# A change to a kernel

A Trainium2 kernel in raw Bass. Each change is traced through the code before it is run; then its result is given, and at the end why.

## The inputs

The reference program's inputs, by name, type and shape:

~~~text
x: float32 [32, 56, 128]
ctx_1024: float32 [32, 1500, 128]
mask_BxS2_bk0: bool [32, 1500]
L0_attn_in_proj_w: float32 [512, 128]
L0_attn_A_log: float32 [256, 16]
L0_attn_B_mat: float32 [256, 16]
L0_attn_C_mat: float32 [256, 16]
L0_attn_out_proj_w: float32 [128, 256]
L0_attn_ln_w: float32 [128]
L0_attn_ln_b: float32 [128]
L0_xattn_ln_x_g: float32 [128]
L0_xattn_ln_x_b: float32 [128]
L0_xattn_ln_l_g: float32 [128]
L0_xattn_ln_l_b: float32 [128]
L0_xattn_q_gamma: float32 [64]
L0_xattn_k_gamma: float32 [64]
L0_xattn_W_q: float32 [128, 128]
L0_xattn_W_kv: float32 [128, 256]
L0_xattn_W_out: float32 [128, 128]
L0_xattn_b_out: float32 [128]
L0_ffn_router_w: float32 [8, 128]
L0_ffn_w1: float32 [128, 1024]
L0_ffn_w2: float32 [1024, 128]
L1_attn_norm_scale: float32 [128]
L1_attn_in_proj_w: float32 [128, 512]
L1_attn_in_proj_b: float32 [512]
L1_attn_out_proj_w: float32 [256, 128]
L1_attn_out_proj_b: float32 [128]
L1_attn_dt_in_w: float32 [256, 64]
L1_attn_dt_in_b: float32 [64]
L1_attn_dt_out_w: float32 [64, 256]
L1_attn_dt_out_b: float32 [256]
L1_attn_b_proj_w: float32 [256, 16]
L1_attn_b_proj_b: float32 [16]
L1_attn_c_proj_w: float32 [256, 16]
L1_attn_c_proj_b: float32 [16]
L1_attn_conv_kernel: float32 [4, 256]
L1_attn_conv_bias: float32 [256]
L1_attn_a_log: float32 [256, 16]
L1_attn_d: float32 [256]
L1_attn_dt_bias: float32 [256]
L1_xattn_Wq: float32 [128, 128]
L1_xattn_bq: float32 [128]
L1_xattn_Wkv: float32 [128, 256]
L1_xattn_bkv: float32 [256]
L1_xattn_Wp: float32 [128, 128]
L1_xattn_bp: float32 [128]
L1_ffn_gate_weight: float32 [8, 128]
L1_ffn_e_score_correction_bias: float32 [8]
L1_ffn_gate_proj: float32 [8, 64, 128]
L1_ffn_up_proj: float32 [8, 64, 128]
L1_ffn_down_proj: float32 [8, 128, 64]
~~~

## The kernel

This version passes the check below. Parts that the changes do not touch are left out, as marked.

~~~python
from contextlib import ExitStack, contextmanager
import numpy as np
import concourse.bass as bass
from concourse import mybir
ALU = mybir.AluOpType
ACT = mybir.ActivationFunctionType
F32 = mybir.dt.float32
BF16 = mybir.dt.bfloat16
U8 = mybir.dt.uint8
AX = mybir.AxisListType.X
RMAX = bass.bass_isa.ReduceOp.max
P = 128
B, L, D = 32, 56, 128
T = B * L
T2 = 2 * L
NT = T // T2
NC = 4
CH = T // NC
BC = B // NC
TPC = NT // NC
# ... lines 21 to 23 left out
KP = 125
KT = S2 // KP
NX0 = 4
NX = 8
E = 8
NEG = -(2.0 ** 100)
# ... lines 30 to 66 left out
    core.lent = []
# ... lines 68 to 71 left out
    core.lent = None
# ... lines 73 to 75 left out
def over(ap, shape):
    return ap.broadcast_to(shape)
def stage_constants(core):
    nc = core.nc
    core.ident = core.sb("ident", [P, P])
    core.ones = core.sb("ones", [P, P])
    core.eps_ln = core.sb("eps_ln", [P, 1])
    core.eps_rms = core.sb("eps_rms", [P, 1])
    core.selector = core.sb("selector", [96, 32, P], BF16)
    core.x_tm = core.sb("x_tm", [T2, NT, D])
    core.xT = core.sb("xT", [D, T])
    zeroed, loaded = core.sem("const_zeroed"), core.sem("const_loaded")
    with nc.Block() as block:
        @block.gpsimd
        def _(pool):
            pool.memset(core.ident[:, :], 0.0).then_inc(zeroed, 1)
# ... lines 92 to 102 left out
def stage_norm(core, name, project=None, factor=1.0, rms=False, gain=None, shift=None,
# ... lines 104 to 108 left out
    with scope(core, name) as (sb, psum):
# ... lines 110 to 112 left out
        keep = core.x_tm if residual else sb("keep", [T2, NT, D])
# ... lines 114 to 118 left out
        with nc.Block() as block:
# ... lines 120 to 134 left out
            def _(ve):
                def statistics(c):
                    tiles = slice(c * TPC, (c + 1) * TPC)
                    if project:
                        ve.wait_ge(projected.sem, projected(c + 1))
                        ve.scalar_tensor_tensor(z[:, tiles, :], core.x_tm[:, tiles, :], factor,
                                                y[0:T2, c, :].rearrange("p (r d) -> p r d", d=D),
                                                ALU.mult, ALU.add).then_inc(added.sem, 1)
# ... lines 143 to 150 left out
                    if rms:
# ... lines 152 to 154 left out
                        ve.tensor_tensor(mv[:, tiles, 1], mv[:, tiles, 1], offset[:, tiles], ALU.add).then_inc(squared.sem, 1)
# ... lines 156 to 162 left out
                def take(c):
                    if ready and c == 0:
                        ve.wait_ge(*ready)
                    ve.wait_ge(turned.sem, turned(c + 1))
                    if gain is None:
                        ve.tensor_copy(outT(c)[0], outT(c)[1](xt[:, c, 0:CH]))
                    elif shift is None:
                        ve.tensor_scalar(outT(c)[0], outT(c)[1](xt[:, c, 0:CH]), gain, None, ALU.mult)
                    else:
                        ve.tensor_scalar(outT(c)[0], outT(c)[1](xt[:, c, 0:CH]), gain, shift, ALU.mult, ALU.add)
# ... lines 173 to 180 left out
            def _(act):
                eps = core.eps_rms if rms else core.eps_ln
                for c in range(NC + 1):
                    if c < NC:
# ... lines 185 to 189 left out
                        act.activation(std[:, tiles], mv[:, tiles, 1], ACT.Sqrt, bias=eps[0:T2, :]).then_inc(roots.sem, 1)
                    if c:
                        act.wait_ge(scales.sem, scales(2 * c))
                        for n in range((c - 1) * TPC, c * TPC):
                            last = act.activation(keep[:, n, :], z[:, n, :], ACT.Identity,
                                                  bias=offset[:, n:n + 1], scale=rstd[:, n:n + 1])
# ... lines 196 to 203 left out
            if final:
                @block.sync
                def _(sp):
                    rows = core.out.rearrange("b t d -> (b t) d").rearrange("(n p) d -> p n d", p=T2)
                    for c in range(NC):
                        tiles = slice(c * TPC, (c + 1) * TPC)
                        sp.wait_ge(normed.sem, normed(c + 1))
                        sp.dma_start(rows[:, tiles, :], keep[:, tiles, :]).then_inc(kept.sem, 16)
# ... lines 212 to 226 left out
TC = 4
# ... lines 228 to 233 left out
def stage_scan(core):
    nc, d = core.nc, core.dram
    with scope(core, "l0s") as (sb, psum):
# ... lines 237 to 243 left out
        sb2, _ = scan_scope.enter_context(scope(core, "l0r"))
# ... lines 245 to 269 left out
        with scan_scope, scope(core, "l0rp") as (_, psum2):
# ... lines 271 to 279 left out
            with nc.Block() as block:
# ... lines 281 to 291 left out
                def _(pe):
                    pe.wait_ge(loads2, 64)
                    for k in range(2):
                        pe.transpose(pu[:, 0, k * NG:(k + 1) * NG], c_gp[:, k, :], core.ident[0:NG, 0:NG]).then_inc(turned, 1)
                @block.scalar
                def _(act):
                    act.wait_ge(turned, 2)
                    act.activation(cA[:, 0, :], pu[:, 0, 0:NG], ACT.Copy, scale=0.5).then_inc(got, 1)
                    act.activation(cA[:, 1, :], pu[:, 0, NG:2 * NG], ACT.Exp).then_inc(got, 1)
                @block.vector
                def _(ve):
                    ve.wait_ge(loads2, 64)
                    ve.tensor_reduce(spread[:, :], core.ident[:, :].rearrange("p (q c) -> p c q", q=P // RB), AX,
                                     ALU.add).then_inc(spreads, 1)
                    ve.wait_ge(spreads, 1)
                    ve.tensor_copy(core.selector[:, :, :], over(spread[0:96, :].unsqueeze(2), [96, 32, P]))
                    for h in range(2):
                        ve.tensor_tensor(eb[:, h, :, :, :].rearrange("p j i s -> p (j i) s"),
                                         over(spread[:, :].unsqueeze(2), [P, RB, DS]),
                                         over(bcol[:, h, :].unsqueeze(1), [P, RB, DS]), ALU.mult)
# ... lines 312 to 314 left out
                    ve.tensor_reduce(a_col[:, :], cA[:, 1, :], AX, ALU.min, negate=True)
# ... lines 316 to 327 left out
            with nc.Block() as block:
                @block.tensor
                def _(pe):
# ... lines 331 to 353 left out
                    def sums(c):
# ... lines 355 to 362 left out
                        if c >= half_way:
                            pe.matmul(py[:, :], core.ident[:, :], yT[:, :, pair_of_chunks(c), :], start=True, stop=False)
# ... lines 365 to 393 left out
                def _(act):
                    def keep(k):
                        h, q, bank = projection(k)
                        act.wait_ge(x_made, k + 1)
                        to = (xs if k < 8 else gate)[:, h].rearrange("p a b -> p (a b)")[:, q * CH:(q + 1) * CH]
                        act.activation(to, bank, ACT.Copy if k < 8 else ACT.Silu).then_inc(x_kept, 1)
                    def fill(c):
# ... lines 401 to 403 left out
                        for w in range(WAVES):
                            half, j0 = wave(w)
                            for gl in range(4):
# ... lines 407 to 409 left out
                                act.activation(u[:, c % RC, :, :, at:at + 2 * B].rearrange("p t r x -> p (t r) x"),
                                               pu[:, n % NPU, :].rearrange("p (a x) -> p a x", x=2 * B),
                                               ACT.Copy).then_inc(filled, 1)
                    for k in range(4):
                        keep(k)
                    fill(0)
                    for k in range(4, 8):
                        keep(k)
                    fill(1)
                    fill(2)
                    for k in range(8, 16):
                        keep(k)
                    for c in range(NCH):
                        if c < half_way:
                            act.wait_ge(y_made, c + 1)
                            act.activation(yT[:, :, pair_of_chunks(c), :],
                                           py[:, :].rearrange("p (h r x) -> p h r x", h=2, r=2), ACT.Copy).then_inc(y_taken, 1)
# ... lines 427 to 429 left out
                def _(ve):
                    def state(c, i, r):
                        return u[:, c % RC, TC - 1 - i if r else i, r, :]
                    def gated(c):
                        ve.wait_ge(y_made, c + 1)
                        for half in range(2):
                            of = slice(half * 2 * TC * B, (half + 1) * 2 * TC * B)
                            to = gT[:, half, :].rearrange("p (b c t) -> p c t b", t=TC, b=B)[:, pair_of_chunks(c)]
                            ve.tensor_tensor(to, py[:, of].rearrange("p (r t b) -> p r t b", r=2, t=TC),
                                             gate[:, half, pair_of_chunks(c), :].rearrange("p r (t b) -> p r t b", b=B),
                                             ALU.mult).then_inc(y_gated, 1)
                    for c in range(NCH):
# ... lines 442 to 444 left out
                        for i in range(TC):
                            t = c * TC + i
                            for r in range(2):
                                if t:
                                    ve.wait_ge(step_done, scanned(t - 1) + r - 1)
                                    prev = state(c, i - 1, r) if i else state(c - 1, TC - 1, r)
                                    ve.scalar_tensor_tensor(state(c, i, r), prev, a_col[:, :], state(c, i, r), ALU.mult,
                                                            ALU.add).then_inc(step_done, 1)
# ... lines 453 to 465 left out
HB, DH = 2, 64
QR = HB * L
# ... lines 468 to 471 left out
def stage_attention(core):
    nc, d = core.nc, core.dram
    with scope(core, "b") as (sb, psum):
        mk = sb("mk", [D, D])
        mv_ext = sb("mv_ext", [D, HB, VW])
        qw = sb("qw", [D, B, QR])
# ... lines 478 to 482 left out
        negmask = sb("negmask", [P, KT, KP], BF16)
        onehot = sb("onehot", [P, B, QR], BF16)
        xc = sb("xc", [KP, NX0, KT, D])
        loads = [core.sem(f"b_load{x}") for x in range(NX)]
        stage_latents(core, mk, mv_ext, qw, latS, vl, wout, bout, negmask, onehot, xc, loads)
        with scope(core, "bm") as (sb2, _):
            att = sb2("att", [P, B, DH])
            with scope(core, "bl") as (sb3, psum3):
                stage_context(core, sb3, psum3, mk, mv_ext, qw, latS, vl, att, negmask, onehot, xc, loads)
            heads_to_features(core, "bh", att, aT, None, bout)
        def project(pe, n, out):
            return pe.matmul(out, aT[:, n * T2:(n + 1) * T2], wout[:, :], start=True, stop=True)
        stage_norm(core, "bn", project=project, outT=by_batch(core.xT))
def context_in(core):
    return core.dram["ctx_1024"].rearrange("b (p k) f -> b p k f", k=KT)
def stage_latents(core, mk, mv_ext, qw, latS, vl, wout, bout, negmask, onehot, xc, ctx_loads):
    nc, d = core.nc, core.dram
    with scope(core, "bq") as (sb, psum):
        w = sb("w", [D, 3, D])
        lng = sb("lng", [D, 4])
        gam = sb("gam", [P, 2])
        lT = sb("lT", [D, B, LP])
        mask8 = sb("mask8", [B, S2], U8)
        loads = core.sem("bq_loads")
        def load(sp):
            sp.dma_start(lng[:, :], d["L0_xattn_ln"]).then_inc(loads, 16)
            sp.dma_start(w[:, 0, :], d["L0_xattn_W_q"]).then_inc(loads, 16)
            sp.dma_start(w[:, 1:3, :], d["L0_xattn_W_kv"].rearrange("i (k o) -> i k o", k=2)).then_inc(loads, 16)
            for h in range(HB):
                for m, name in enumerate(("L0_xattn_q_gamma", "L0_xattn_k_gamma")):
                    sp.dma_start(gam[h * DH:(h + 1) * DH, m:m + 1], d[name].rearrange("(p a) -> p a", a=1)).then_inc(loads, 16)
            sp.dma_start(wout[:, :], d["L0_xattn_W_out"]).then_inc(loads, 16)
            sp.dma_start(bout[:, :], d["L0_xattn_b_out"].partition_broadcast(T2)).then_inc(loads, 16)
            sp.dma_start(mask8[:, :], d["mask_BxS2_bk0"]).then_inc(loads, 16)
            for n in range(NX0):
# ... lines 518 to 523 stand in the diff
                   beside={"sync": load, "gpsimd": zeros}, ready=(loads, ALL))
        with scope(core, "bw") as (sb2, psum2):
            gw = sb2("gw", [D, 2, D])
            bias = sb2("bias", [D, D])
            negmean = sb2("negmean", [D, D])
            mkT = sb2("mkT", [P, D])
            qk = sb2("qk", [P, NT, 4, DH])
            sq = sb2("sq", [P, 2, TPC, 4, DH])
            ss = sb2("ss", [P, NT, 4])
# ... lines 533 to 538 stand in the diff
            widened = [core.sem(f"bw_widened{h}") for h in range(HB)]
            latted = [core.sem(f"bw_latted{h}") for h in range(HB)]
            QB = 3
            def wide_out(c, h):
                return qw[:, c * BC:(c + 1) * BC, h * L:(h + 1) * L], ps[:, 6 + h, 0:CH].rearrange("p (b t) -> p b t", t=L)
            def lat_out(c, h):
                return (latS[:, c * BC:(c + 1) * BC, h, :],
                        ps[h * LP:h * LP + L, 0, 0:CH].rearrange("p (b t) -> p b t", t=L))
            with nc.Block() as block:
                @block.tensor
                def _(pe):
                    def products(c):
                        for n in range(c * TPC, (c + 1) * TPC):
                            if n >= QB:
                                pe.wait_ge(s["taken"], 2 * (n - QB + 1))
                            pe.matmul(ps[:, 1 + n % QB, 0:3 * D], lT[:, 2 * n:2 * n + 2, :], w[:, :, :], start=True,
                                      stop=True).then_inc(s["qkv"], 1)
                    def turn(c):
                        pe.wait_ge(s["unit"], c + 1)
                        for which in range(2):
                            if c:
                                pe.wait_ge(s[("keptq", "keptk")[which]], c)
                            for r in range(TPC):
                                last = pe.transpose(ps[:, 4 + which, r * P:(r + 1) * P],
                                                    qk[:, c * TPC + r, 2 * which:2 * which + 2, :].rearrange("p h d -> p (h d)"),
                                                    core.ident[:, :])
                            last.then_inc(s["turned"], 1)
                    def wide(c):
                        pe.wait_ge(s["keptq"], c + 1)
                        if c == 0:
                            pe.wait_ge(s["mktc"], 1)
                        for h in range(HB):
                            if c:
                                pe.wait_ge(widened[h], c)
                            rows = slice(h * DH, (h + 1) * DH)
                            pe.matmul(ps[:, 6 + h, 0:CH], mkT[rows, :], qT[rows, c * BC:(c + 1) * BC, 0:L], start=True,
                                      stop=True).then_inc(s["wide"], 1)
                    def latents(c):
                        pe.wait_ge(s["keptk"], c + 1)
                        if c:
                            for h in range(HB):
                                pe.wait_ge(latted[h], c)
                        for r in range(BC):
                            b = c * BC + r
                            for h in range(HB):
                                rows = slice(h * DH, (h + 1) * DH)
# ... lines 585 to 603 stand in the diff
                @block.gpsimd
                def _(pool):
                    for c in range(NC):
                        pool.wait_ge(s["taken"], 2 * (c + 1) * TPC)
                        if c >= 2:
# ... lines 609 to 620 stand in the diff
                        for n in range(c * TPC, (c + 1) * TPC):
                            act.wait_ge(s["qkv"], n + 1)
                            act.activation(qk[:, n, :, :], ps[:, 1 + n % QB, 0:2 * D].rearrange("p (k d) -> p k d", d=DH),
                                           ACT.Copy).then_inc(s["taken"], 1)
                            act.activation(vl[:, n, :, 0:DH], ps[:, 1 + n % QB, 2 * D:3 * D].rearrange("p (h d) -> p h d", d=DH),
                                           ACT.Copy).then_inc(s["taken"], 1)
                    def root(c):
                        of = slice(c * TPC, (c + 1) * TPC)
                        act.wait_ge(s["ss"], c + 1)
                        act.activation(inv[:, of, :], ss[:, of, :], ACT.Sqrt, scale=1.0 / DH).then_inc(s["root"], 1)
                    def keep(c):
                        act.wait_ge(s["turned"], 2 * c + 2)
                        act.activation(kT[:, c * BC:(c + 1) * BC, :].rearrange("p b t -> p (b t)"), ps[:, 5, :],
                                       ACT.Copy).then_inc(s["keptk"], 1)
                    def evict(c):
                        act.wait_ge(s["wide"], 2 * c + 2)
                        act.activation(*wide_out(c, 1), ACT.Copy).then_inc(widened[1], 1)
# ... lines 638 to 660 stand in the diff
                                     ALU.mult).then_inc(s["gamma"], 1)
                    ve.wait_ge(s["mean"], 1)
                    ve.wait_ge(s["fold"], 3)
# ... lines 664 to 675 stand in the diff
                        ve.tensor_tensor(qk[:, of, :, :], qk[:, of, :, :], over(inv[:, of, :].unsqueeze(3), [P, TPC, 4, DH]),
# ... lines 677 to 684 stand in the diff
                        ve.wait_ge(s["wide"], 2 * c + 1)
# ... lines 686 to 697 stand in the diff
    SUB = 3
    KS = KT // SUB
    KA = 2
    NX = len(ctx_loads)
    more = sb("more", [KP, NX - NX0, KT, D])
    stats = sb("stats", [KP, 2, KT, 6])
    total = sb("total", [KP, 2, KT])
    apart = sb("apart", [KP, 2, KT])
    within = sb("within", [KP, 2, KT])
    rstd = sb("rstd", [KP, 2, KT])
    shift = sb("shift", [KP, 2, KT])
    xcT = sb("xcT", [D, 2, KT * KP])
    sq = sb("sq", [KP, 2, KS, HB, DH])
    ss = sb("ss", [KP, 2, KT, HB])
    inv = sb("inv", [KP, 2, KT, HB])
    sc = sb("sc", [P, 3, KT + 1, QR])
    top = sb("top", [P, 2, QR])
    topall = sb("topall", [P, 2, QR])
    plat = sb("plat", [P, QP])
    mixT = sb("mixT", [D, 2, QP])
    rden = sb("rden", [P, HB])
    peak = sb("peak", [QR, 2])
    diag = sb("diag", [QR, 2, QR])
    pX = psum("pX", [P, SUB, 512])
    pM = psum("pM", [P, 512])
    pS = psum("pS", [P, SUB, 512])
    pO = psum("pO", [P, 512])
    mix_at, val_at = slice(0, QR), slice(256, 256 + HB * VW)
    topT_at, wide_at = slice(0, P), slice(256, 256 + QR)
    names = ("const stats spread within lnv rstd shift xc xc_act turned xcT keys sq ss floor lninv inv raw scaled lats "
# ... lines 728 to 737 left out
    with nc.Block() as block:
# ... lines 739 to 745 left out
        def _(pool):
            fills = [(sc[:, buf, KT, :], NEG) for buf in range(3)] + [(top[96:P, buf, :], NEG) for buf in range(2)]
# ... lines 748 to 753 left out
            def subtract(n):
                pool.wait_ge(s["topall"], n + 1)
                pool.tensor_tensor(sc[0:KP, n % 3, :, :], sc[0:KP, n % 3, :, :],
                                   over(topall[0:KP, n % 2, :].unsqueeze(1), [KP, KT + 1, QR]),
                                   ALU.subtract).then_inc(s["subbed"], 1)
            def normalise(n):
# ... lines 760 to 764 left out
                pool.tensor_tensor(shift[:, b, :], total[:, b, :], rstd[:, b, :], ALU.mult).then_inc(s["shift"], 1)
                pool.wait_ge(s["shift"], 2 * n + 1)
                pool.tensor_scalar(shift[:, b, :], shift[:, b, :], -0.5, 1.0, ALU.mult, ALU.add).then_inc(s["shift"], 1)
                pool.wait_ge(s["shift"], 2 * n + 2)
                for t in range(KT - KA):
                    last = pool.tensor_scalar(context(n)[:, t, :], context(n)[:, t, :],
                                              rstd[:, b, t:t + 1], shift[:, b, t:t + 1], ALU.mult, ALU.add)
                last.then_inc(s["xc"], 1)
            def moments(n):
# ... lines 774 to 779 left out
                pool.tensor_tensor(apart[:, b, :], mean[:, :, 0], mean[:, :, 1], ALU.subtract).then_inc(s["spread"], 1)
                pool.tensor_tensor(total[:, b, :], mean[:, :, 0], mean[:, :, 1], ALU.add)
                pool.tensor_tensor(within[:, b, :], sums[:, :, 0], sums[:, :, 1], ALU.add).then_inc(s["spread"], 1)
# ... lines 783 to 787 left out
                pool.tensor_tensor(within[:, b, :], within[:, b, :], apart[:, b, :], ALU.add).then_inc(s["within"], 1)
            steps(((5, subtract), (1, normalise), (0, moments)))
        @block.vector
        def _(ve):
            def statistics(n):
# ... lines 793 to 795 left out
                for t in range(KT):
                    last = ve.bn_stats(stats[:, n % 2, t, :], context(n)[:, t, :])
                last.then_inc(s["stats"], 1)
            def scale(n):
                ve.wait_ge(s["inv"], n + 1)
# ... lines 801 to 804 left out
                for u in range(SUB):
                    tiles = slice(u * KS, (u + 1) * KS)
                    ve.wait_ge(s["raw"], n * SUB + u + 1)
                    ve.tensor_tensor(sc[0:KP, n % 3, tiles, :].rearrange("p k (h q) -> p k h q", h=HB),
                                     pS[0:KP, u, 0:KS * QR].rearrange("p (k h q) -> p k h q", k=KS, h=HB),
                                     over(inv[:, n % 2, tiles, :].unsqueeze(3), [KP, KS, HB, L]),
# ... lines 811 to 820 left out
            def maximum(n):
# ... lines 822 to 825 left out
                ve.tensor_reduce(top[0:KP, n % 2, :], sc[0:KP, n % 3, :, :].rearrange("p k q -> p q k"), AX,
                                 ALU.max).then_inc(s["top"], 1)
            def overall(n):
# ... lines 829 to 831 left out
                ve.tensor_reduce(peak[:, n % 2:n % 2 + 1], pM[0:QR, topT_at], AX, ALU.max).then_inc(s["peak"], 1)
            def lengths(n):
                if n >= 2:
                    ve.wait_ge(s["lninv"], n - 1)
                for u in range(SUB):
                    ve.wait_ge(s["sq"], n * SUB + u + 1)
                    ve.tensor_reduce(ss[:, n % 2, u * KS:(u + 1) * KS, :], sq[:, (n * SUB + u) % 2, :, :, :], AX,
                                     ALU.add).then_inc(s["ss"], 1)
                ve.wait_ge(s["ss"], SUB * (n + 1))
                ve.tensor_scalar(ss[:, n % 2, :, :], ss[:, n % 2, :, :], 1e-16 * DH, None, ALU.max).then_inc(s["floor"], 1)
            steps(((0, statistics), (4, overall), (3, scale), (6, weigh), (3, maximum), (2, lengths)))
        @block.scalar
        def _(act):
            load_tables(nc, act, LN_EXP_TABLES)
            def evict(n, u):
                act.wait_ge(s["turned"], n * SUB + u + 1)
                if n >= 2 and u == 0:
                    act.wait_ge(s["raw"], SUB * (n - 1))
                act.activation(xcT[:, n % 2, u * KS * KP:(u + 1) * KS * KP], pX[:, u, 0:KS * KP],
                               ACT.Copy).then_inc(s["xcT"], 1)
            def evict_two(n):
                evict(n, 0)
                evict(n, 1)
            def evict_last(n):
                evict(n, 2)
            def take_mix(n):
# ... lines 858 to 862 left out
                act.activation(mixT[:, n % 2, :].rearrange("p (h q) -> p h q", h=HB)[:, :, 0:L],
                               pO[:, mix_at].rearrange("p (h q) -> p h q", h=HB), ACT.Copy).then_inc(s["mixT"], 1)
            def inverse(n):
                act.wait_ge(s["floor"], n + 1)
                if n >= 2:
                    act.wait_ge(s["scaled"], SUB * (n - 1))
                act.activation(inv[:, n % 2, :, :], ss[:, n % 2, :, :], ACT.Ln, scale=1.0 / DH).then_inc(s["lninv"], 1)
                act.wait_ge(s["lninv"], n + 1)
                act.activation(inv[:, n % 2, :, :], inv[:, n % 2, :, :], ACT.Exp, scale=-0.5).then_inc(s["inv"], 1)
            def take_latents(n):
# ... lines 873 to 877 left out
                act.activation(sc[0:L, n % 3, KT, :].rearrange("p (h q) -> p h q", h=HB), latS[:, n, :, :],
                               ACT.Copy).then_inc(s["lats"], 1)
            def exponential(n):
                act.wait_ge(s["subbed"], n + 1)
                act.activation(sc[0:KP, n % 3, 0:KT, :], sc[0:KP, n % 3, 0:KT, :], ACT.Exp).then_inc(s["probs"], 1)
                if n >= 2:
                    act.wait_ge(s["val"], n - 1)
                act.activation(plat[n % 2 * LP:n % 2 * LP + L, :].rearrange("p (h q) -> p h q", h=HB)[:, :, 0:L],
                               sc[0:L, n % 3, KT, :].rearrange("p (h q) -> p h q", h=HB), ACT.Exp).then_inc(s["probs"], 1)
            def diagonal(n):
# ... lines 888 to 890 left out
                act.activation(diag[:, n % 2, :], core.ident[0:QR, 0:QR], ACT.Identity,
                               scale=peak[:, n % 2:n % 2 + 1]).then_inc(s["diag"], 1)
            def take_peak(n):
# ... lines 894 to 896 left out
                act.activation(topall[:, n % 2, :], pM[:, wide_at], ACT.Copy).then_inc(s["topall"], 1)
            def square(n, u):
                m = n * SUB + u
                act.wait_ge(s["keys"], m + 1)
                if m >= 2:
                    act.wait_ge(s["ss"], m - 1)
                act.activation(sq[:, m % 2, :, :, :], pX[0:KP, u, :].rearrange("p (k h d) -> p k h d", k=KS, h=HB),
                               ACT.Square).then_inc(s["sq"], 1)
# ... lines 905 to 909 left out
            def normalise(n):
                act.wait_ge(s["shift"], 2 * n + 2)
                for t in range(KT - KA, KT):
                    last = act.activation(context(n)[:, t, :], context(n)[:, t, :], ACT.Identity,
                                          bias=shift[:, n % 2, t:t + 1], scale=rstd[:, n % 2, t:t + 1])
                last.then_inc(s["xc_act"], 1)
            def roots(n):
# ... lines 917 to 920 left out
                act.activation(rstd[:, n % 2, :], within[:, n % 2, :], ACT.Ln, bias=core.eps_ln[0:KP, :],
                               scale=1.0 / D).then_inc(s["lnv"], 1)
                act.wait_ge(s["lnv"], n + 1)
                act.activation(rstd[:, n % 2, :], rstd[:, n % 2, :], ACT.Exp, scale=-0.5).then_inc(s["rstd"], 1)
# ... lines 925 to 927 left out
        def _(pe):
            def turn(n, u):
# ... lines 930 to 933 left out
                if n:
                    pe.wait_ge(s["sq"], m - SUB + 1)
                for r in range(KS):
                    last = pe.transpose(pX[:, u, r * KP:(r + 1) * KP], context(n)[:, u * KS + r, :],
                                        core.ident[0:KP, 0:KP])
# ... lines 939 to 944 left out
            def keys(n):
                for u in range(SUB):
                    m = n * SUB + u
                    pe.wait_ge(s["xcT"], m + 1)
                    for r in range(KS):
                        at = slice((u * KS + r) * KP, (u * KS + r + 1) * KP)
                        last = pe.matmul(pX[0:KP, u, r * D:(r + 1) * D], xcT[:, n % 2, at], mk[:, :], start=True, stop=True)
                    last.then_inc(s["keys"], 1)
            def scores(n, u):
                if n:
                    pe.wait_ge(s["scaled"], SUB * (n - 1) + u + 1)
                for r in range(KS):
                    pe.matmul(pS[0:KP, u, r * QR:(r + 1) * QR], negmask[:, u * KS + r, :], onehot[:, n, :],
# ... lines 958 to 968 left out
            def turn_peaks(n):
# ... lines 970 to 974 left out
                pe.transpose(pM[0:QR, topT_at], top[:, n % 2, :], core.ident[:, :]).then_inc(s["topT"], 1)
            def widen_peaks(n):
                pe.wait_ge(s["diag"], n + 1)
                pe.matmul(pM[:, wide_at], core.ones[0:QR, :], diag[:, n % 2, :], start=True, stop=True).then_inc(s["wide"], 1)
# ... lines 979 to 996 left out
def rank_below(ve, s, values, earlier, lots, rank, n, limit, out):
# ... lines 998 to 1002 left out
    ve.tensor_tensor(lots[1], lots[1], over(earlier.unsqueeze(1), shape), ALU.mult).then_inc(s.sem, 1)
    ve.wait_ge(s.sem, s(3))
    ve.tensor_tensor(lots[0], lots[0], lots[1], ALU.add).then_inc(s.sem, 1)
    ve.wait_ge(s.sem, s(4))
    ve.tensor_reduce(rank, lots[0], AX, ALU.add).then_inc(s.sem, 1)
# ... lines 1008 to 1011 left out
def route(ve, chain, built, probs, prob, bias_row, choice, pairs, best, lots, earlier, rank, used, total):
# ... lines 1013 to 1015 left out
    if bias_row is not None:
        ranked = choice[:, :, :]
        ve.tensor_tensor(ranked, prob[:, :, :], over(bias_row[:, :].unsqueeze(1), [T2, NT, E]), ALU.add).then_inc(chain.sem, 1)
        ve.wait_ge(chain.sem, chain(1))
        two = ranked.rearrange("p n (g k) -> p n g k", k=2)
        ve.tensor_tensor(pairs[:, :, :], two[:, :, :, 0], two[:, :, :, 1], ALU.add).then_inc(chain.sem, 1)
# ... lines 1022 to 1026 left out
        ve.tensor_tensor(ranked.rearrange("p n (g k) -> p n g k", k=2), two,
                         over(best[:, :, :].unsqueeze(3), [T2, NT, h, 2]), ALU.mult).then_inc(chain.sem, 1)
        ve.wait_ge(chain.sem, chain(1))
        ve.tensor_scalar(ranked, ranked, 0.0, None, ALU.add).then_inc(chain.sem, 1)
# ... lines 1031 to 1035 left out
    ve.tensor_reduce(total[:, :], used[:, :, :], AX, ALU.add).then_inc(chain.sem, 1)
    ve.wait_ge(chain.sem, chain(2))
    ve.tensor_scalar(total[:, :], total[:, :], 1e-20, None, ALU.add).then_inc(chain.sem, 1)
    ve.wait_ge(chain.sem, chain(3))
    ve.reciprocal(total[:, :], total[:, :]).then_inc(chain.sem, 1)
    ve.wait_ge(chain.sem, chain(4))
    ve.tensor_tensor(used[:, :, :], used[:, :, :], over(total[:, :].unsqueeze(2), [T2, NT, E]), ALU.mult).then_inc(chain.sem, 1)
    ve.wait_ge(chain.sem, chain(5))
    chain.base += 5
def stage_weighed(core, name, weights_T, load, products, openings, mixes, project, expert):
# ... lines 1046 to 1054 left out
    with scope(core, name) as (sb, psum):
# ... lines 1056 to 1061 left out
        total = sb("total", [T2, NT])
# ... lines 1063 to 1072 left out
        with nc.Block() as block:
# ... lines 1074 to 1103 left out
            def _(act):
# ... lines 1105 to 1108 left out
                for c in range(NC + 1):
                    if c < NC:
                        tiles = slice(c * TPC, (c + 1) * TPC)
                        act.wait_ge(s["moments"], c + 1)
                        act.activation(std[:, tiles], mv[:, tiles, 1], ACT.Sqrt, bias=core.eps_ln[0:T2, :]).then_inc(s["roots"], 1)
                    if c:
                        act.wait_ge(s["scales"], 2 * c)
                        for n in range((c - 1) * TPC, c * TPC):
                            last = act.activation(core.x_tm[:, n, :], z[:, n, :], ACT.Identity,
                                                  bias=offset[:, n:n + 1], scale=rstd[:, n:n + 1])
                        last.then_inc(s["normed"], 1)
            @block.vector
            def _(ve):
                route(ve, chain, s["built"], s["probs"], prob, None, None, None, None, lots, earlier, rank, used, total)
                def weigh(n, half, r):
# ... lines 1124 to 1130 left out
                    ve.scalar_tensor_tensor(z[:, n, :], pj[0:T2, (n * HALVES + half) % 4, r * D:(r + 1) * D], used[:, n, own:own + 1],
                                            z[:, n, :] if half or r else core.x_tm[:, n, :], ALU.mult, ALU.add).then_inc(s["weighed"], 1)
# ... lines 1133 to 1161 left out
def stage_experts0(core):
    nc, d = core.nc, core.dram
    NB = 4
    with scope(core, "f0") as (sb, psum):
# ... lines 1166 to 1176 left out
        def products(pe, c):
            if c == 0:
                pe.wait_ge(loads, 32)
            for n in range(c * E, (c + 1) * E):
                if n >= NB:
                    pe.wait_ge(rects, n - NB + 1)
                pe.matmul(ph[:, n % NB, 0:CH], w1[:, n % E, :], core.xT[:, c * CH:(c + 1) * CH], start=True,
                          stop=True).then_inc(up, 1)
# ... lines 1185 to 1206 left out
def split_exactly(ve, s, value, low, parts):
    for p, part in enumerate(parts):
        ve.tensor_copy(low, value).then_inc(s.sem, 1)
        ve.wait_ge(s.sem, s(1))
        ve.tensor_copy(part, low).then_inc(s.sem, 1)
        if p < 2:
            ve.tensor_tensor(value, value, low, ALU.subtract).then_inc(s.sem, 1)
        ve.wait_ge(s.sem, s(3 if p < 2 else 2))
        s.base += 3 if p < 2 else 2
def stage_experts1(core):
# ... lines 1217 to 1222 left out
    with scope(core, "f1") as (sb, psum):
# ... lines 1224 to 1239 left out
        total = sb("total", [T2, NT])
        low = sb("low", [T2, NT, E], BF16)
# ... lines 1242 to 1249 left out
        py = psum("py", [P, NC, 512])
# ... lines 1251 to 1257 left out
        with nc.Block() as block:
# ... lines 1259 to 1321 left out
            def _(act):
# ... lines 1323 to 1325 left out
                for n in range(UNITS):
# ... lines 1327 to 1331 left out
                    act.activation(unit(n)[2], pu[:, 2 + n % 2, 0:CH], ACT.Copy).then_inc(s["taken"], 1)
                for c in range(NC):
                    act.wait_ge(s["turned"], c + 1)
                    act.activation(parts[:, c * CH:(c + 1) * CH], py[0:96, c, 0:CH], ACT.Copy).then_inc(s["kept"], 1)
                for c in range(NC + 1):
                    if c < NC:
                        tiles = slice(c * TPC, (c + 1) * TPC)
                        act.wait_ge(s["moments"], c + 1)
                        act.activation(std[:, tiles], mv[:, tiles, 1], ACT.Sqrt, bias=core.eps_ln[0:T2, :]).then_inc(s["roots"], 1)
                    if c:
                        act.wait_ge(s["scales"], 2 * c)
                        for n in range((c - 1) * TPC, c * TPC):
                            last = act.activation(core.x_tm[:, n, :], z[:, n, :], ACT.Identity,
                                                  bias=offset[:, n:n + 1], scale=rstd[:, n:n + 1])
                        last.then_inc(s["normed"], 1)
            @block.vector
            def _(ve):
# ... lines 1349 to 1353 left out
                def statistics(c):
                    tiles = slice(c * TPC, (c + 1) * TPC)
                    ve.wait_ge(s["projected"], c + 1)
                    ve.tensor_tensor(z[:, tiles, :], core.x_tm[:, tiles, :], py[0:T2, c, :].rearrange("p (r d) -> p r d", d=D),
                                     ALU.add).then_inc(s["added"], 1)
# ... lines 1359 to 1376 left out
                ve.tensor_scalar(total[:, :], total[:, :], 1.0, None, ALU.mult).then_inc(s["cut"], 1)
# ... lines 1378 to 1384 left out
def stage_mamba(core):
# ... lines 1386 to 1388 left out
    with scope(core, "m") as (sb, psum):
# ... lines 1390 to 1398 left out
        with scope(core, "mi") as (sb2, _):
            xnT = sb2("xnT", [D, T])
            scale = sb2("scale", [D, 1])
# ... lines 1402 to 1440 left out
            low = sb2("low", [96, T], BF16)
# ... lines 1442 to 1451 left out
            with scope(core, "mip") as (_, psum2), nc.Block() as block:
                ps = psum2("ps", [P, 8, 512])
                @block.gpsimd
                def _(pool):
                    pool.tensor_scalar(bout[:, :], bout[:, :], 0.5, None, ALU.mult).then_inc(s["bias"], 1)
                    pool.wait_ge(s["bias"], 1)
# ... lines 1458 to 1485 left out
                def _(act):
                    act.wait_ge(s["zero"], 3)
                    for k in range(4 * NC):
# ... lines 1489 to 1491 left out
                        if k < 2 * NC:
                            act.activation(pre[:, h, c * BC:(c + 1) * BC, 3:TP],
                                           ps[:, k % 8, 0:CH].rearrange("p (b t) -> p b t", t=L), ACT.Identity,
                                           bias=col[:, h, BIAS_U:BIAS_U + 1]).then_inc(s["ur"], 1)
                        else:
                            act.activation(sz[:, h, cols], ps[:, k % 8, 0:CH], ACT.Silu,
                                           bias=col[:, h, BIAS_Z:BIAS_Z + 1]).then_inc(s["ur"], 1)
                    for h in range(H2):
                        act.wait_ge(s["conv"], 4 * (h + 1))
                        act.activation(u[:, h, :], e1[:, h, :], ACT.Silu, bias=col[:, h, CONV_B:CONV_B + 1]).then_inc(s["u"], 1)
                    for c in range(NC):
                        act.wait_ge(s["pr"], c + 1)
                        act.activation(dtr[:, c * CH:(c + 1) * CH], ps[0:R, c, 0:CH], ACT.Identity, bias=dtb[:, :]).then_inc(s["r"], 1)
# ... lines 1505 to 1510 left out
                    for h in range(H2):
                        act.wait_ge(s["low_e"], h + 1)
                        for m, (scale_of, _, out) in enumerate(quadratics):
                            act.activation(out[:, h, :], e1[:, h, :], ACT.Square, bias=roots[:, m:m + 1],
                                           scale=scale_of).then_inc(s["squares"], 1)
                    for c in range(NC):
                        act.wait_ge(s["pbc"], c + 1)
                        act.activation(bc[:, c * CH:(c + 1) * CH], ps[0:96, 4 + c, 0:CH], ACT.Tanh, bias=bcb[:, :]).then_inc(s["bc"], 1)
                @block.vector
                def _(ve):
# ... lines 1521 to 1523 left out
                    ve.tensor_tensor(ubias[:, :], col[:, :, DT_B], col[:, :, DT_B2], ALU.add).then_inc(s["zero"], 1)
                    for h in range(H2):
# ... lines 1526 to 1528 left out
                        for k in range(1, 4):
                            ve.wait_ge(s["conv"], 4 * h + k)
                            ve.scalar_tensor_tensor(out, pre[:, h, :, k:k + L], col[:, h, TAP + k:TAP + k + 1], out,
                                                    ALU.mult, ALU.add).then_inc(s["conv"], 1)
                    ve.wait_ge(s["zero"], 4)
                    ve.wait_ge(s["u"], 2)
                    for k in range(H2 * NC):
                        h, c = k // NC, k % NC
                        ve.wait_ge(s["pd"], k + 1)
                        ve.tensor_scalar(e1[:, h, c * CH:(c + 1) * CH], ps[:, k, 0:CH], ubias[:, h:h + 1], 0.0,
                                         ALU.add, ALU.min).then_inc(s["neg"], 1)
# ... lines 1540 to 1557 left out
                    for p in range(3):
                        ve.tensor_copy(low[:, :], bc[:, :]).then_inc(chain.sem, 1)
# ... lines 1560 to 1562 left out
                        if p < 2:
                            for q in range(p + 1, 3):
                                one = slice(32 * q, 32 * q + 32)
                                ve.tensor_tensor(bc[one, :], bc[one, :], low[one, :], ALU.subtract).then_inc(chain.sem, 1)
# ... lines 1567 to 1581 left out
        with scope(core, "msp") as (_, psum2), nc.Block() as block:
# ... lines 1583 to 1586 left out
            def _(pe):
# ... lines 1588 to 1599 left out
                def add(n):
# ... lines 1601 to 1634 left out
            def _(act):
                def copy_b(n):
# ... lines 1637 to 1639 left out
                    act.activation(bs[:, n % NU, :], pb[:, n % 2, 0:CH], ACT.Copy).then_inc(s["bcopied"], 1)
# ... lines 1641 to 1643 left out
                for n in range(UNITS):
# ... lines 1645 to 1647 left out
                    act.activation(da[:, n % 2, 0:CH].rearrange("p (b t) -> p b t", t=L)[:, :, 1:L],
                                   dt[:, half, cols].rearrange("p (b t) -> p b t", t=L)[:, :, 1:L],
                                   ACT.Exp, scale=alog[:, half, st:st + 1]).then_inc(s["decay"], 1)
# ... lines 1651 to 1653 left out
            def _(ve):
# ... lines 1655 to 1664 left out
                def skip(g):
                    _, half, _, cols = unit(g * DS)
                    ve.wait_ge(s["summed"], (g + 1) * DS)
                    ve.scalar_tensor_tensor(gT[:, half, cols], u[:, half, cols], col[:, half, SKIP:SKIP + 1],
                                            py[:, g % 2, 0:CH], ALU.mult, ALU.add).then_inc(s["out"], 1)
                for n in range(UNITS):
                    ve.wait_ge(s["decay"], n + 1)
                    ve.wait_ge(s["db"], n + 1)
                    ve.tensor_tensor_scan(hs[:, n % NU, :], da[:, n % 2, 0:CH], h_in[:, n % NU, :], 0.0, ALU.mult,
                                          ALU.add).then_inc(s["scan"], 1)
# ... lines 1675 to 1694 left out
def heads_to_features(core, name, att, aT, bias, out_bias):
    nc = core.nc
    moved, took = core.shared("h_moved"), core.shared("h_took")
    with scope(core, name) as (_, psum), nc.Block() as block:
        ps = psum("ps", [P, 2, 512])
# ... lines 1700 to 1712 left out
        def _(ve):
            for g in range(B // 4):
                ve.wait_ge(moved.sem, moved(g + 1))
                for h in range(2):
# ... lines 1717 to 1720 left out
                    else:
                        ve.tensor_scalar(dst, src, bias[:, h:h + 1], None, ALU.add).then_inc(took.sem, 1)
# ... lines 1723 to 1729 left out
def stage_causal(core):
    nc, d = core.nc, core.dram
    with scope(core, "c") as (sb, psum):
# ... lines 1733 to 1736 left out
        with scope(core, "cl") as (sb2, psum2):
# ... lines 1738 to 1756 left out
            with scope(core, "cq") as (_, psum3), nc.Block() as block:
                ps = psum3("ps", [P, 8, 512])
# ... lines 1759 to 1819 left out
                def _(act):
                    act.wait_ge(spread, 2)
                    act.wait_ge(pre, NC)
                    for x in range(HR):
                        to, of = keys_at(NC - 1, x)
# ... lines 1825 to 1834 left out
                def _(ve):
# ... lines 1836 to 1843 left out
                    ve.tensor_reduce(head4[:, :].rearrange("p (q i) -> p q i", i=2),
                                     head[:, :].rearrange("p (r i q) -> p q i r", i=2, q=2), AX, ALU.add).then_inc(spread, 1)
# ... lines 1846 to 1850 left out
                    for c in range(NC - 1):
                        ve.wait_ge(pre, c + 1)
                        for x in range(HR):
                            to, of = keys_at(c, x)
# ... lines 1855 to 1861 left out
            with scope(core, "clp") as (_, psum3), nc.Block() as block:
# ... lines 1863 to 1866 left out
                def _(pool):
                    for n in range(NPR):
                        pool.wait_ge(s["top"], n + 1)
                        pool.tensor_tensor(sc[:, n % 3, :, 0:L], sc[:, n % 3, :, 0:L],
                                           over(top[:, n % 2, :].unsqueeze(2), [P, H1, L]), ALU.subtract).then_inc(s["less"], 1)
# ... lines 1872 to 1922 left out
                def _(act):
# ... lines 1924 to 1934 left out
                    def evict(n):
                        for g in range(2):
                            act.wait_ge(s["turned"], 2 * n + g + 1)
                            if n >= 2 and g == 0:
                                act.wait_ge(s["val"], n - 1)
                            act.activation(pT[:, n % 2, 4 * g:4 * g + 4, :].rearrange("p x q -> p (x q)"), pT2[:, g, :],
                                           ACT.Copy).then_inc(s["pT"], 1)
# ... lines 1942 to 1973 left out
                            ve.tensor_tensor(bp[:, :], bp[:, :], pO[0:T2, 1, bias_at], ALU.add).then_inc(s["bias"], 1)
# ... lines 1975 to 1981 left out
        core = Core(nc, dram, out, ctx)
# ... lines 1983 to 2031 left out
~~~

## The check

Each version is built for the chip and then run in the instruction-level simulator with its race detector on. The run must end, and the outputs must be finite and agree with the reference within bounds. A version can fail by a data race, a semaphore race, a deadlock, NaN or inf, wrong values, a read of memory that it has not written, or a refusal by the build. The simulator fills memory that was never written with NaN and refuses most reads of bytes that still belong to an earlier tile.

## Change 1, to the kernel above

~~~diff
--- before.py
+++ after.py
@@ -518,6 +518,7 @@
                 sp.dma_start(xc[:, n, :, :], context_in(core)[n]).then_inc(ctx_loads[n], 16)
         def zeros(pool):
             pool.memset(lT[:, :, L:LP], 0.0)
+            pool.memset(negmask[:, :, :], 0.0)
         ALL = 10 * 16
         stage_norm(core, "bln", residual=False, gain=lng[:, 2:3], shift=lng[:, 3:4],
                    outT=lambda c: (lT[:, c * BC:(c + 1) * BC, 0:L], lambda ap: ap.rearrange("p (b t) -> p b t", t=L)),
@@ -533,6 +534,8 @@
             inv = sb2("inv", [P, NT, 4])
             qT = sb2("qT", [P, B, LP])
             kT = sb2("kT", [P, B, LP])
+            low = sb2("low", [B, 1])
+            floor = sb2("floor", [P, 1])
             ps = psum2("ps", [P, 8, 512])
             names = "fold mean m mkt mktc qkv taken sq ss root inv unit turned keptq keptk wide lat widened latted gamma masked".split()
             s = {n: core.sem(f"bw_{n}") for n in names}
@@ -585,19 +588,19 @@
                                 last = pe.matmul(ps[h * LP:h * LP + L, 0, r * L:(r + 1) * L], kT[rows, b, 0:L], qT[rows, b, 0:L],
                                                  start=True, stop=True)
                         last.then_inc(s["lat"], 1)
-                    products(0)
+                    for c in range(NC - 1):
+                        products(c)
                     pe.wait_ge(s["fold"], 3)
                     out = ps[:, 0, 0:2 * D]
                     pe.matmul(out, negmean[:, :], gw[:, :, :], start=True, stop=False)
                     pe.matmul(out, bias[:, :], w[:, 1:3, :], start=False, stop=True).then_inc(s["mean"], 1)
+                    pe.wait_ge(s["m"], 2)
+                    pe.transpose(ps[:, 0, 0:D], mk[:, :], core.ident[:, :]).then_inc(s["mkt"], 1)
                     for c in range(NC + 1):
-                        if c + 1 < NC:
-                            products(c + 1)
-                        if c == 0:
-                            pe.wait_ge(s["m"], 2)
-                            pe.transpose(ps[:, 0, 0:D], mk[:, :], core.ident[:, :]).then_inc(s["mkt"], 1)
                         if c < NC:
                             turn(c)
+                        if c == 0:
+                            products(NC - 1)
                         if c:
                             wide(c - 1)
                             latents(c - 1)
@@ -609,12 +612,6 @@
                             pool.wait_ge(s["ss"], c - 1)
                         tiles = qk[:, c * TPC:(c + 1) * TPC, :, :]
                         pool.tensor_tensor(sq[:, c % 2, :, :, :], tiles, tiles, ALU.mult).then_inc(s["sq"], 1)
-                        if c == 0:
-                            pool.tensor_copy(onehot[:, :, :], over(core.ident[:, 0:B].unsqueeze(2), [P, B, QR]))
-                    pool.memset(negmask[:, :, :], 0.0).then_inc(s["masked"], 1)
-                    pool.wait_ge(s["masked"], 1)
-                    pool.tensor_scalar(negmask[0:B, :, :], mask8[:, :].rearrange("b (p k) -> b k p", k=KT), 1.0, -NEG,
-                                       ALU.subtract, ALU.mult)
                 @block.scalar
                 def _(act):
                     def take(c):
@@ -638,23 +635,34 @@
                         act.wait_ge(s["lat"], c + 1)
                         act.activation(*lat_out(c, 1), ACT.Copy).then_inc(latted[1], 1)
                     take(0)
-                    for c in range(NC + 1):
-                        if c + 1 < NC:
-                            take(c + 1)
-                        if c == 0:
-                            act.wait_ge(s["mkt"], 1)
-                            act.activation(mkT[:, :], ps[:, 0, 0:D], ACT.Copy).then_inc(s["mktc"], 1)
-                        if c < NC:
-                            root(c)
-                        if c < NC:
-                            keep(c)
-                        if c:
-                            evict(c - 1)
+                    take(1)
+                    act.wait_ge(s["masked"], 1)
+                    act.activation(onehot[:, :, :], over(core.ident[:, 0:B].unsqueeze(2), [P, B, QR]), ACT.Copy)
+                    root(0)
+                    take(2)
+                    act.wait_ge(s["mkt"], 1)
+                    act.activation(mkT[:, :], ps[:, 0, 0:D], ACT.Copy).then_inc(s["mktc"], 1)
+                    root(1)
+                    keep(0)
+                    take(3)
+                    root(2)
+                    keep(1)
+                    evict(0)
+                    root(3)
+                    keep(2)
+                    evict(1)
+                    act.activation(negmask[0:B, :, :], mask8[:, :].rearrange("b (p k) -> b k p", k=KT), ACT.Identity,
+                                   bias=low[:, :], scale=-NEG)
+                    keep(3)
+                    evict(2)
+                    evict(3)
                 @block.vector
                 def _(ve):
                     ve.memset(negmean[:, :], -HINV).then_inc(s["fold"], 1)
                     ve.tensor_scalar(gw[:, :, :], w[:, 1:3, :], lng[:, 0:1], None, ALU.mult).then_inc(s["fold"], 1)
                     ve.tensor_scalar(bias[:, :], core.ones[:, :], lng[:, 1:2], HINV, ALU.mult, ALU.mult).then_inc(s["fold"], 1)
+                    ve.memset(low[:, :], NEG).then_inc(s["masked"], 1)
+                    ve.memset(floor[:, :], 1e-8).then_inc(s["gamma"], 1)
                     ve.memset(vl[:, :, :, DH:VW], 1.0)
                     ve.memset(mv_ext[:, :, DH:VW], HINV)
                     ve.tensor_scalar(gam[:, 0:1], gam[:, 0:1], gam[:, 1:2], float(DH) ** -0.5, ALU.mult,
@@ -664,12 +672,16 @@
                     ve.tensor_tensor(mk[:, :], gw[:, 0, :], ps[:, 0, 0:D], ALU.add).then_inc(s["m"], 1)
                     ve.tensor_tensor(mv_ext[:, :, 0:DH], gw[:, 1, :].rearrange("p (h d) -> p h d", h=HB),
                                      ps[:, 0, D:2 * D].rearrange("p (h d) -> p h d", h=HB), ALU.add).then_inc(s["m"], 1)
+                    def total(c):
+                        ve.wait_ge(s["sq"], c + 1)
+                        ve.tensor_reduce(ss[:, c * TPC:(c + 1) * TPC, :], sq[:, c % 2, :, :, :], AX, ALU.add).then_inc(s["ss"], 1)
                     def unit(c):
                         of = slice(c * TPC, (c + 1) * TPC)
-                        ve.wait_ge(s["sq"], c + 1)
-                        ve.tensor_reduce(ss[:, of, :], sq[:, c % 2, :, :, :], AX, ALU.add).then_inc(s["ss"], 1)
                         ve.wait_ge(s["root"], c + 1)
-                        ve.tensor_scalar(inv[:, of, :], inv[:, of, :], 1e-8, None, ALU.max).then_inc(s["inv"], 1)
+                        if c == 0:
+                            ve.wait_ge(s["gamma"], 2)
+                        ve.tensor_tensor(inv[:, of, :], inv[:, of, :], over(floor[:, :].unsqueeze(2), [P, TPC, 4]),
+                                         ALU.max).then_inc(s["inv"], 1)
                         ve.wait_ge(s["inv"], 2 * c + 1)
                         ve.reciprocal(inv[:, of, :], inv[:, of, :]).then_inc(s["inv"], 1)
                         ve.wait_ge(s["inv"], 2 * c + 2)
@@ -677,8 +689,6 @@
                                          ALU.mult).then_inc(s["unit"], 1)
                     def keep(c):
                         ve.wait_ge(s["turned"], 2 * c + 1)
-                        if c == 0:
-                            ve.wait_ge(s["gamma"], 1)
                         ve.tensor_scalar(qT[:, c * BC:(c + 1) * BC, :].rearrange("p b t -> p (b t)"), ps[:, 4, :], gam[:, 0:1],
                                          None, ALU.mult).then_inc(s["keptq"], 1)
                     def evict(c):
@@ -686,12 +696,17 @@
                         ve.tensor_copy(*wide_out(c, 0)).then_inc(widened[0], 1)
                         ve.wait_ge(s["lat"], c + 1)
                         ve.tensor_copy(*lat_out(c, 0)).then_inc(latted[0], 1)
-                    for c in range(NC + 1):
+                    total(0)
+                    total(1)
+                    for c in range(NC + 2):
                         if c < NC:
                             unit(c)
-                            keep(c)
-                        if c:
-                            evict(c - 1)
+                        if c + 2 < NC:
+                            total(c + 2)
+                        if 1 <= c < NC + 1:
+                            keep(c - 1)
+                        if c >= 2:
+                            evict(c - 2)
 def stage_context(core, sb, psum, mk, mv_ext, qw, latS, vl, att, negmask, onehot, xc, ctx_loads):
     nc = core.nc
     ctx_dram = context_in(core)
~~~

### Trace

**Step 1. Diff hunks.**
- `zeros(pool)` gains a memset of `negmask` in the "bln" stage.
- New SBUF tensors: `low` [B, 1] and `floor` [P, 1].
- PE: `products(0)` becomes `for c in range(NC - 1): products(c)`. The `mean` group and the `mkt` transpose follow it, and `products(NC - 1)` moves behind `turn(0)`. Banks 0 to 3; semaphores `qkv`, `taken`, `fold`, `mean`, `m`, `mkt`.
- Pool: the `onehot` copy and the `negmask` memset, wait and tensor_scalar go.
- ACT: the loop is unrolled into `take`, `root`, `keep` and `evict` calls. It now writes `onehot` and `negmask`, and waits on `masked`.
- VE: memsets of `low` (`masked`) and `floor` (`gamma`) are added. `total(c)` is split out of `unit(c)`, and the floor is applied by `tensor_tensor`. The `gamma` wait moves from `keep(0)` to `unit(0)` and asks 2. The calls are skewed.

**Step 2. Constants.** T = 32·56 = 1792, T2 = 112, NT = 16, NC = 4, TPC = 4, BC = 8, QB = 3. `products(c)` covers n = 4c to 4c+3, and three calls cover n = 0 to 11. `range(NC - 1)` is 0, 1, 2, as the names suggest.

**Step 3. New operands on the early path.** `low` and `floor` are written by VE memsets before any wait that releases their readers. `masked` reaches 1 from the `low` memset, the only increment left on that name. `gamma` reaches 2 from the `floor` memset plus the `gam` tensor_scalar, both issued before VE's wait on `mean`, so the wait in `unit(0)` is satisfiable. `over(floor[:, :].unsqueeze(2), [P, TPC, 4])` starts as [P, 1, 1] and broadcasts along free dimensions only, which VectorE can read. With `low` = -2^100 and scale = 2^100, the ACT mask formula gives 0 for mask 1 and NEG for mask 0, matching the removed subtract and multiply.

**Step 4. PE's first run.** The guard is `if n >= QB: pe.wait_ge(s["taken"], 2 * (n - QB + 1))`.
- n = 0, 1, 2: no wait; banks 1, 2, 3.
- n = 3: `taken` 2, bank 1.
- n = 7: `taken` 10.
- n = 9: 14.
- n = 10: 16.
- n = 11: 2·(11 − 3 + 1) = 18, bank 3.

So PE passes out of `products(2)` only once ACT has emptied tile n = 8. Only after that come `pe.wait_ge(s["fold"], 3)` and the two matmuls ending in `.then_inc(s["mean"], 1)`. Does PE's reorder window let those matmuls overtake? The Trainium skill's TensorE page confines the reordering to weight loads pulled ahead; matmuls start and end in program order. The `mean` increment therefore lies behind the wait for 18.

**Step 5. ACT's first run.** `take(0)` handles n = 0 to 3 and leaves `taken` = 8. `take(1)` handles n = 4 to 7 and leaves 16. Each waits `qkv` ≥ n + 1, which PE supplies: n = 7 needs only `taken` 10, present after n = 4. Then `act.wait_ge(s["masked"], 1)` is met by VE's early memset, and `onehot` is written. Next comes `root(0)`, whose line is `act.wait_ge(s["ss"], c + 1)`, so `ss` ≥ 1. `take(2)`, which would empty n = 8 and bring `taken` to 18, comes after `root(0)` on the same queue. Up to here `taken` stands at 16.

**Step 6. Who raises `ss`?** The only increment is now in `total(c)`: `ve.tensor_reduce(ss[...], sq[...]).then_inc(s["ss"], 1)` after `ve.wait_ge(s["sq"], c + 1)`. Pool gives `sq` = 1 after `taken` 8 and `sq` = 2 after `taken` 16; neither is stuck. For c = 2 Pool waits for `taken` 24 and cannot help.

**Step 7. Where VE stands when `total(0)` is due.** VE's order is: memset `negmean`, `gw`, `bias` (`fold` 3), `low`, `floor`, `vl`, `mv_ext`, `gam`, then `ve.wait_ge(s["mean"], 1)`, `ve.wait_ge(s["fold"], 3)`, the `mk` and `mv_ext` additions, then the function definitions, then `total(0)`. Defining `total` emits nothing; its first call stands after the final `def evict`. So `total(0)` cannot issue until `mean` is 1. Could another increment of `mean` meet that wait? The only printed increment is the second matmul of PE's group.

**Step 8. The cycle, with values.**
- PE: at n = 11, waits `taken` ≥ 18, has 16.
- ACT: in `root(0)`, waits `ss` ≥ 1, has 0.
- VE: waits `mean` ≥ 1, has 0.
- `mean` needs PE past n = 11.

PE waits on ACT, ACT on VE, VE on PE. Pool waits for `taken` 24 and lies outside the cycle as a victim. No timing changes this: each order is program order on one engine. In the earlier code only `products(0)` stood before the `mean` group; its largest wait was `taken` 2, supplied by `take(0)`, so VE was freed in time. With two rounds in front the largest wait would be 10, within `take(1)`'s 16; the third round's last tile alone crosses that line.

**Step 9. Anything failing before the stop?** The executed part is n = 0 to 10 in banks 1 to 3, `qk` and `vl` copies, two squares, `onehot` and VE's preamble. Bank reuse is guarded by `taken`, which counts both copies of a tile. `vl` columns 0 to DH and DH to VW are disjoint between ACT and VE. `onehot` has ACT as its one writer here, and its reader is in a later stage. `core.ident` is a constant of an earlier stage. The `negmask` memset now runs in the "bln" stage; the lines that follow `zeros` there are left out, but the only access to `negmask` in this block comes after `evict(1)` on ACT, which is never reached. Nothing in this part races.

**Step 10. Later places, briefly.** `products(3)` behind `turn(0)` asks `taken` up to 26, which needs n = 12 from `take(3)`. ACT reaches that after `keep(0)`, which needs only `turn(0)`; this would close. Bank 0 passes from the `mean` reads to the transpose by `m` ≥ 2, then to `latents(0)` through `mktc` in `wide(0)`. Dropping the `gamma` wait in `keep` is covered by the wait in `unit(0)`, earlier on the same engine. No second fault shows here.

**Step 11. Verdict.** One fault is certain on every schedule: the cycle of `taken`, `ss` and `mean` in the "bw" block, met before any output is formed. The forecast is a deadlock, with PE at tile 11, ACT at `root(0)` and VE at its wait on `mean`.

Verdict before the run: it deadlocks (chance of passing: 2 in 100).

### Result

The version deadlocked.

~~~text
DeadlockException: Deadlock detected!
simulate(): machine quiescent with 54 timeline(s) still parked — deadlock:
  core 0 I-2878: parked on SemWait { wait: SyncWait { sync_type: semaphore, id: 128, ant_name: Some("bw_taken"), wait_mode: sem_ge_imm, wait_value: Some(18), wait_reg: None }, receive_overhead_ns: 29 }
  core 0 I-3034: parked on SemWait { wait: SyncWait { sync_type: semaphore, id: 128, ant_name: Some("bw_taken"), wait_mode: sem_ge_imm, wait_value: Some(24), wait_reg: None }, receive_overhead_ns
~~~

## Trying a fix

Step 8 found this: `bw_taken` 18 is PE's wait at n = 11, and 24 fits Pool at c = 2; the message is cut there. The repair can raise `taken` to 18 without `root(0)`. Swapping it with `take(2)` keeps PE's three early rounds.

~~~diff
--- before.py
+++ after.py
@@ -639,6 +639,6 @@
                     act.wait_ge(s["masked"], 1)
                     act.activation(onehot[:, :, :], over(core.ident[:, 0:B].unsqueeze(2), [P, B, QR]), ACT.Copy)
+                    take(2)
                     root(0)
-                    take(2)
                     act.wait_ge(s["mkt"], 1)
                     act.activation(mkT[:, :], ps[:, 0, 0:D], ACT.Copy).then_inc(s["mktc"], 1)
~~~

`take(2)` needs only `qkv` and lifts `taken` to 24, so PE passes tile 11 and raises `mean`; VE then reaches `total(0)`, and `root(0)` gets `ss` 1. Pool's third square still waits for `ss` 1, behind `total(0)`. The later counts close: `take(3)` follows `turn(0)`, and `total(3)` needs `taken` 32. The swap adds no buffer use. What remains is the newly reached mask activation and floor broadcast. Chance of passing: 88 in 100.

The patched version passed the check.

The run bears out the fault: with `take(2)` ahead of `root(0)` the check passes, though the patched version was not run on a chip. The patch cures the cycle. It gives up the early place of `root(0)`, which now waits behind ACT's third round of copies. By the same counts, moving `products(2)` behind the `mean` group on PE would mend it too; that was not run. The mask and floor hunks passed only together with the rest.

## Why change 1 failed

The rule comes from the code: increments that stand behind a wait on one engine cannot help to meet that wait, directly or through other engines. Before the change one round of products stood ahead of the `mean` group, and ACT's first copies freed its slots without any help from VE. A chip would hang too (not run): the Trainium skill's hang page names unsatisfiable semaphore waits as a usual cause.

The trace in hindsight. The forecast was right. Steps 4 to 8 decided it, and their counts are correct.

Step 9 is false in "the lines that follow `zeros` there are left out": the call to `stage_norm`, with `"gpsimd": zeros`, is printed; what is left out is the part of `stage_norm` that would run it. Nothing in the finding rests on that.

The printed part of the message reports no error before the stop, which agrees with Step 9. Step 10 names no second fault; the lines it closes also stand in the patched version, whose pass supports it in the simulator.

To carry over. When a change moves work that waits for buffer slots ahead of an instruction another engine needs, compute the largest slot wait in front of it and compare it with the count the releasing engine reaches before its own first wait that depends on that instruction, directly or through other engines.
